# A change to a kernel

A Trainium2 kernel in raw Bass. Each change is traced through the code before it is run; then its result is given, and at the end why.

## The inputs

From the reference program:

~~~python
kernel_name = 'mk_macaron_d1_jaxref_r4_4f53df'
_drawn_inputs = setup_inputs
def setup_inputs(seed: int=0):
    np.random.seed(seed)
    _w = jnp.asarray
    def _L0_attn_setup():
        import jax, jax.numpy as jnp
        import numpy as np
        B, S, D, H, R = (8, 256, 256, 8, 32)
        DH = D // H
        def _lowrank(xh, U, V, b):
            t = jnp.einsum('bshd,hrd->bshr', xh, V)
            return jnp.einsum('bshr,hdr->bshd', t, U) + b
        key = jax.random.key(seed)
        ks = jax.random.split(key, 10)
        p = lambda k, shape: jax.random.normal(k, shape, dtype=jnp.float32) * 0.02
        return {'x': jax.random.normal(ks[0], (B, S, D), dtype=jnp.float32), 'Uq': p(ks[1], (H, DH, R)), 'Vq': p(ks[2], (H, R, DH)), 'bq': p(ks[3], (H, DH)), 'Uk': p(ks[4], (H, DH, R)), 'Vk': p(ks[5], (H, R, DH)), 'bk': p(ks[6], (H, DH)), 'Uv': p(ks[7], (H, DH, R)), 'Vv': p(ks[8], (H, R, DH)), 'bv': p(ks[9], (H, DH))}
    _L0_attn_in = _L0_attn_setup()
    def _L0_ffn_setup():
        import math
        import jax, jax.numpy as jnp
        import numpy as np
        B, T, D = (4, 1024, 256)
        H = 16
        HD = D // H
        CAP = int(1024 * 0.125)
        DFF = int(D * 4 * 2 / 3)
        EPS = 1e-06
        def rmsnorm(x, g):
            return x * jax.lax.rsqrt(jnp.mean(x * x, axis=-1, keepdims=True) + EPS) * g
        key = jax.random.key(seed)
        ks = jax.random.split(key, 9)
        s = lambda k, shape: jax.random.normal(k, shape, jnp.float32) * 0.02
        return {'x': jax.random.normal(ks[0], (B, T, D), jnp.float32), 'w_router': s(ks[1], (D,)), 'W_qkv': s(ks[2], (3 * D, D)), 'W_out': s(ks[3], (D, D)), 'g1': jnp.ones((D,), jnp.float32), 'g2': jnp.ones((D,), jnp.float32), 'W1': s(ks[4], (DFF, D)), 'W2': s(ks[5], (DFF, D)), 'W3': s(ks[6], (D, DFF))}
    _L0_ffn_in = _L0_ffn_setup()
    _d = {'L0_attn_x': _L0_attn_in['x'], 'L0_attn_Uq': _L0_attn_in['Uq'], 'L0_attn_Vq': _L0_attn_in['Vq'], 'L0_attn_bq': _L0_attn_in['bq'], 'L0_attn_Uk': _L0_attn_in['Uk'], 'L0_attn_Vk': _L0_attn_in['Vk'], 'L0_attn_bk': _L0_attn_in['bk'], 'L0_attn_Uv': _L0_attn_in['Uv'], 'L0_attn_Vv': _L0_attn_in['Vv'], 'L0_attn_bv': _L0_attn_in['bv'], 'L0_ffn_w_router': _L0_ffn_in['w_router'], 'L0_ffn_W_qkv': _L0_ffn_in['W_qkv'], 'L0_ffn_W_out': _L0_ffn_in['W_out'], 'L0_ffn_g1': _L0_ffn_in['g1'], 'L0_ffn_g2': _L0_ffn_in['g2'], 'L0_ffn_W1': _L0_ffn_in['W1'], 'L0_ffn_W2': _L0_ffn_in['W2'], 'L0_ffn_W3': _L0_ffn_in['W3']}
    _x0 = _d['L0_attn_x']
    _d['L0_attn_x'] = jax.random.normal(jax.random.fold_in(jax.random.key(seed), 1), (8, 2048, 256), dtype=_x0.dtype)
    del _x0
    return _d
def setup_inputs(seed=0):
    import zlib
    import numpy as np
    out = dict(_drawn_inputs(seed))
    spreads = {'L0_ffn_g1': (1.0, 0.6), 'L0_ffn_g2': (1.0, 0.6)}
    factors = {'L0_attn_Uq': 8.0,
     'L0_attn_Vq': 8.0,
     'L0_attn_bq': 8.0,
     'L0_attn_Uk': 8.0,
     'L0_attn_Vk': 8.0,
     'L0_attn_Uv': 8.0,
     'L0_attn_Vv': 8.0,
     'L0_attn_bv': 4.111,
     'L0_ffn_w_router': 8.0,
     'L0_ffn_W_qkv': 8.0,
     'L0_ffn_W_out': 8.0,
     'L0_ffn_W1': 8.0,
     'L0_ffn_W2': 8.0,
     'L0_ffn_W3': 8.0}
    for name, (base, spread) in spreads.items():
        noise = np.random.default_rng([zlib.crc32(name.encode()), seed]).standard_normal(out[name].shape)
        drawn = base * np.exp(spread * noise) if base else spread * noise
        out[name] = jnp.asarray(drawn.astype(out[name].dtype))
    for name, factor in factors.items():
        out[name] = (out[name] * factor).astype(out[name].dtype)
    return out
~~~

## The kernel

This version passes the check below. Parts that the changes do not touch are left out, as marked.

~~~python
from contextlib import ExitStack, contextmanager
import concourse.bass as bass
from concourse import mybir
P = 128
F32 = mybir.dt.float32
F32R = mybir.dt.float32r
U32 = mybir.dt.uint32
I32 = mybir.dt.int32
ALU = mybir.AluOpType
ACT = mybir.ActivationFunctionType
AX = mybir.AxisListType
B, S, D = 8, 2048, 256
T = S // P
H, DH = 8, 32
HG = P // DH
NG = H // HG
CAP = 128
FH, FD = 16, 16
DFF = 682
DFF_HALF = DFF // 2
DFF_TILES = (DFF + P - 1) // P
LN_EPS = 1e-5
RMS_EPS = 1e-6
LOWEST = -3.0e38
class Chain:
    def __init__(self, engine, semaphore, base=0):
        self.engine, self.semaphore, self.base, self.n = engine, semaphore, base, 0
    def step(self, instruction):
        self.n += 1
        instruction.then_inc(self.semaphore, 1)
        self.engine.wait_ge(self.semaphore, self.base + self.n)
        return instruction
@contextmanager
def cleared_semaphores(nc):
    used = []
    yield used
    nc.clear_and_free_semaphores(used)
# ... lines 38 to 47 stand in the diff
        def sb(name, shape, dt=F32):
            return ctx.enter_context(nc.sbuf_tensor(f"{tag}_{name}", shape, dt))
        def sem(name):
            handle = nc.alloc_semaphore(f"{tag}_{name}")
            used.append(handle)
            return handle
        xb = sb("x", [P, NBUF, TG, D])
        ab = sb("add", [P, NBUF, TG, D]) if adding else None
        yb = sb("y", [P, NBUF, TG, D])
        w = sb("w", [P, D])
        wsum = sb("wsum", [P, 1])
        junk = sb("junk", [P, 4, D])
        stats = sb("stats", [P, NBUF, TG, 6])
        sm = sb("small", [P, NBUF, 12, TG])
        sall = sb("sall", [P, GROUPS, TG])
        sT = sb("sT", [P, P])
        ones = sb("ones", [P, P])
        ident = sb("ident", [P, P])
        pt = ctx.enter_context(nc.psum_tensor(f"{tag}_pt", [P, P], F32))
        pw = ctx.enter_context(nc.psum_tensor(f"{tag}_pw", [P, 512], F32))
        w_in = sem("w_in")
        w_copied = sem("w_copied")
        x_in = [sem(f"x_in{i}") for i in range(NBUF)]
        a_in = [sem(f"a_in{i}") for i in range(NBUF)]
        added = sem("added")
        dve_own = sem("dve_own")
        var_ready = sem("var_ready")
        std_ready = sem("std_ready")
# ... lines 76 to 82 stand in the diff
        transposed = sem("transposed")
        sT_done = sem("sT_done")
        s_out = sem("s_out")
# ... lines 86 to 106 stand in the diff
            pool.wait_ge(id_ready, 1)
# ... lines 108 to 188 stand in the diff
            pe.wait_ge(scores_done, GROUPS)
            nc.tensor.transpose(pt[:], sall[:].rearrange("p b t -> p (b t)"), ident[:]).then_inc(transposed, 1)
class FfnWeights:
    COUNT = 8 * 16
    def __init__(self, nc, tag, ctx, w_qkvT, w_outT, g1, g2, w1T, w2T, w3T):
        NC = D // P
        def sb(name, shape):
            return ctx.enter_context(nc.sbuf_tensor(f"{tag}_{name}", shape, F32))
        self.sources = (w_qkvT, w_outT, w1T, w2T, w3T, g1, g2)
        self.tiles = (sb("wqkv", [P, NC, 3 * D]), sb("wout", [P, NC, D]), sb("w1", [P, NC, DFF]),
                      sb("w2", [P, NC, DFF]), sb("w3", [P, DFF_TILES, D]), sb("gain", [P, 2, NC]))
        used = ctx.enter_context(cleared_semaphores(nc))
        self.loaded = nc.alloc_semaphore(f"{tag}_loaded")
        used.append(self.loaded)
    def load(self, queue):
        w_qkvT, w_outT, w1T, w2T, w3T, g1, g2 = self.sources
        wqkv, wout, w1, w2, w3, gain = self.tiles
        full = DFF // P
        queue.dma_start(wqkv[:], w_qkvT.rearrange("(c p) n -> p c n", p=P)).then_inc(self.loaded, 16)
        queue.dma_start(wout[:], w_outT.rearrange("(c p) n -> p c n", p=P)).then_inc(self.loaded, 16)
        queue.dma_start(w1[:], w1T.rearrange("(c p) n -> p c n", p=P)).then_inc(self.loaded, 16)
        queue.dma_start(w2[:], w2T.rearrange("(c p) n -> p c n", p=P)).then_inc(self.loaded, 16)
        queue.dma_start(w3[:, 0:full, :], w3T[0:full * P, :].rearrange("(c p) n -> p c n", p=P)
                        ).then_inc(self.loaded, 16)
        queue.dma_start(w3[0:DFF - full * P, full, :], w3T[full * P:DFF, :]).then_inc(self.loaded, 16)
        queue.dma_start(gain[:, 0, :], g1).then_inc(self.loaded, 16)
        queue.dma_start(gain[:, 1, :], g2).then_inc(self.loaded, 16)
def pick_tokens(nc, tag, scores, picked, weights):
    QUARTERS = 4
    Q = B * QUARTERS
    L = S // QUARTERS
    with ExitStack() as ctx:
        used = ctx.enter_context(cleared_semaphores(nc))
        def sb(name, shape, dt=F32):
            return ctx.enter_context(nc.sbuf_tensor(f"{tag}_{name}", shape, dt))
        def sem(name):
            handle = nc.alloc_semaphore(f"{tag}_{name}")
            used.append(handle)
            return handle
# ... lines 228 to 241 left out
        junk = sb("junk", [P, 4, (QUARTERS - 1) * CAP])
        before = sb("before", [P, 2, Q])
# ... lines 244 to 249 left out
        own_done = sem("own")
# ... lines 251 to 264 left out
        def _(sp):
            sp.dma_start(sc[:], scores.rearrange("(q t) p -> q (t p)", q=Q)).then_inc(loaded, 16)
            weights.load(sp)
# ... lines 268 to 285 left out
        def _(dve):
            nc.vector.memset(before[:], 0.0).then_inc(zeroed, 1)
            own = Chain(dve, own_done)
            dve.wait_ge(loaded, 16)
            for r in range(CAP // 8):
                eight = slice(8 * r, 8 * r + 8)
# ... lines 292 to 305 left out
            for b in range(B):
                first, end = b * QUARTERS, (b + 1) * QUARTERS
                for q in range(first, end):
                    for side, lists, op in ((0, (first, q), ALU.is_ge), (1, (q + 1, end), ALU.is_gt)):
# ... lines 310 to 313 left out
                        nc.vector.tensor_scalar(
                            junk[:, n % 4, 0:(lists[1] - lists[0]) * CAP],
                            all_top[:, lists[0]:lists[1], :].rearrange("p q c -> p (q c)"), topT[:, q:q + 1], None,
                            op, ALU.add, accum_out=before[:, side, q:q + 1]).then_inc(counted, 1)
# ... lines 318 to 344 left out
def routed_ffn(nc, tag, x, add, picked, weights, y):
    adding = add is not None
    NB = 4
    ROUNDS = B // NB
# ... lines 349 to 352 left out
    with ExitStack() as ctx:
# ... lines 354 to 356 left out
        def sem(name):
            handle = nc.alloc_semaphore(f"{tag}_{name}")
            used.append(handle)
            return handle
        wqkv, wout, w1, w2, w3, gain = weights.tiles
# ... lines 362 to 371 left out
        ads = sb("ads", [P, B, D]) if adding else None
        stats = sb("stats", [P, B, 6])
        sm = sb("small", [P, ROUNDS, 16, NB])
# ... lines 375 to 395 left out
        x_in = [sem(f"x_in{b}") for b in range(B)]
        rows_ready = sem("rows_ready")
        dve_own = sem("dve_own")
        var_ready = sem("var_ready")
        std_ready = sem("std_ready")
# ... lines 401 to 413 left out
        scores_done = sem("scores_done")
# ... lines 415 to 438 left out
        stats_done = sem("stats_done")
# ... lines 440 to 454 left out
        def _(pool):
            for i in range(ROUNDS):
                for b in range(i * NB, i * NB + NB):
                    rows = bass.IndirectOffsetOnAxis(ap=picked[:, b:b + 1], axis=0)
                    nc.gpsimd.indirect_dma_start(out=xs[:, b, :], out_offset=None, in_=x, in_offset=rows
                                                 ).then_inc(x_in[b], 16)
                    if adding:
                        nc.gpsimd.indirect_dma_start(out=ads[:, b, :], out_offset=None, in_=add, in_offset=rows
                                                     ).then_inc(x_in[b], 16)
            own = Chain(pool, consts)
# ... lines 465 to 475 left out
            for i in range(ROUNDS):
                for b in range(i * NB, i * NB + NB):
                    if adding:
                        pool.wait_ge(x_in[b], 32)
                        nc.gpsimd.tensor_tensor(xs[:, b, :], xs[:, b, :], ads[:, b, :], ALU.add
                                                ).then_inc(rows_ready, 1)
            for i in range(ROUNDS):
                def at(s):
                    return i * NB + s + 1
                for s in range(NB):
                    pool.wait_ge(recip_done, at(s))
                    nc.gpsimd.tensor_tensor(
                        att[:, s, DVE_HEADS:FH], att[:, s, DVE_HEADS:FH],
                        rowsum[:, s, DVE_HEADS:FH].unsqueeze(2).to_broadcast([P, FH - DVE_HEADS, P]),
                        ALU.mult).then_inc(pool_probs_done, 1)
                for s in range(NB):
                    pool.wait_ge(row_done, at(s))
                    nc.gpsimd.indirect_dma_start(
                        out=y, out_offset=bass.IndirectOffsetOnAxis(ap=picked[:, at(s) - 1:at(s)], axis=0),
# ... lines 495 to 497 left out
        def _(dve):
            dve.wait_ge(consts, 6)
            own = Chain(dve, dve_own)
            own.step(nc.vector.tensor_reduce(parity[:], head_of[:].rearrange("p (a two) -> p two a", two=2),
                                             AX.X, ALU.add))
            dve.wait_ge(weights_in, WEIGHTS)
            def c(i, n):
                return sm[:, i, n, :]
            def newton(i, r, var, scratch, out, done):
                own.step(nc.vector.tensor_tensor(c(i, scratch), c(i, r), c(i, r), ALU.mult))
                own.step(nc.vector.tensor_tensor(c(i, scratch), c(i, scratch), c(i, var), ALU.mult))
                own.step(nc.vector.tensor_scalar(c(i, scratch), c(i, scratch), -0.5, 1.5, ALU.mult, ALU.add))
                nc.vector.tensor_tensor(c(i, out), c(i, r), c(i, scratch), ALU.mult).then_inc(done, 1)
                dve.wait_ge(done, i + 1)
            for i in range(ROUNDS):
                now = slice(i * NB, (i + 1) * NB)
                for s in range(NB):
                    if adding:
                        dve.wait_ge(rows_ready, i * NB + s + 1)
                    else:
                        dve.wait_ge(x_in[i * NB + s], 16)
                    nc.vector.bn_stats(stats[:, i * NB + s, :], xs[:, i * NB + s, :]).then_inc(stats_done, 1)
                dve.wait_ge(stats_done, (i + 1) * NB)
                me, m2e, mo, m2o = (stats[:, now, n] for n in (1, 2, 4, 5))
                own.step(nc.vector.tensor_tensor(c(i, 0), me, mo, ALU.add))
                own.step(nc.vector.tensor_tensor(c(i, 1), me, mo, ALU.subtract))
                own.step(nc.vector.tensor_tensor(c(i, 2), m2e, m2o, ALU.add))
                own.step(nc.vector.scalar_tensor_tensor(c(i, 1), c(i, 1), 0.25, c(i, 1), ALU.mult, ALU.mult))
                own.step(nc.vector.scalar_tensor_tensor(c(i, 2), c(i, 2), 1.0 / D, c(i, 1), ALU.mult, ALU.add))
                nc.vector.tensor_scalar(c(i, 3), c(i, 2), LN_EPS, None, ALU.add).then_inc(var_ready, 1)
                dve.wait_ge(std_ready, i + 1)
                own.step(nc.vector.reciprocal(c(i, 5), c(i, 4)))
                newton(i, 5, 3, 6, 7, rstd_ready)
                own.step(nc.vector.tensor_tensor(c(i, 8), c(i, 2), c(i, 7), ALU.mult))
                own.step(nc.vector.tensor_tensor(c(i, 8), c(i, 8), c(i, 7), ALU.mult))
                own.step(nc.vector.scalar_tensor_tensor(c(i, 10), c(i, 0), -0.5, c(i, 7), ALU.mult, ALU.mult))
                nc.vector.tensor_scalar(c(i, 8), c(i, 8), RMS_EPS, None, ALU.add).then_inc(ms_ready, 1)
                dve.wait_ge(rms_ready, i + 1)
                own.step(nc.vector.reciprocal(c(i, 5), c(i, 9)))
                newton(i, 5, 8, 6, 11, scale_ready)
            for i in range(ROUNDS):
                def at(s):
                    return i * NB + s + 1
                for s in range(NB):
                    for g in range(NC):
                        if s == 0 and g == 0:
                            dve.wait_ge(qk_done, i + 1)
                        last = nc.vector.tensor_tensor(
                            kspread[:, s, g],
                            ps[:, BANK_K + g, s * P:(s + 1) * P].unsqueeze(1).to_broadcast([P, GH, P]),
                            head_of[:].unsqueeze(2).to_broadcast([P, GH, P]), ALU.mult)
                    last.then_inc(spread_done, 1)
                def mask(s):
                    dve.wait_ge(scores_done, at(s))
# ... lines 552 to 555 left out
                    own.step(nc.vector.tensor_reduce(rowmax[:, s], att[:, s], AX.X, ALU.max, negate=True))
                    nc.vector.tensor_scalar(rowmax[:, s], rowmax[:, s], ATT_SCALE, None, ALU.mult).then_inc(max_done, 1)
                def normalize(s):
                    dve.wait_ge(exp_done, at(s))
                    nc.vector.reciprocal(rowsum[:, s], rowsum[:, s]).then_inc(recip_done, 1)
                    dve.wait_ge(recip_done, at(s))
                    nc.vector.tensor_tensor(
                        att[:, s, 0:DVE_HEADS], att[:, s, 0:DVE_HEADS],
                        rowsum[:, s, 0:DVE_HEADS].unsqueeze(2).to_broadcast([P, DVE_HEADS, P]),
                        ALU.mult).then_inc(dve_probs_done, 1)
# ... lines 566 to 571 left out
                for s in range(NB):
                    o = ps[:, BANK_O + s % 2, :].rearrange("p (g two t) -> p two g t", g=NC, two=2)
                    dve.wait_ge(pv_done, at(s))
                    own.step(nc.vector.tensor_scalar(odd[:, s % 2], o[:, 1], parity[:, 1:2], None, ALU.mult))
                    nc.vector.scalar_tensor_tensor(oT[:, :, s, :], o[:, 0], parity[:, 0:1], odd[:, s % 2],
                                                   ALU.mult, ALU.add).then_inc(oT_done, 1)
                for s in range(NB):
# ... lines 579 to 582 left out
                    own.step(nc.vector.tensor_tensor_reduce(out=sq[:, s, :], in0=xr[:, s, :], in1=xr[:, s, :],
                                                            scale=1.0, scalar=0.0, op0=ALU.mult, op1=ALU.add,
                                                            accum_out=sm[:, i, 12, s:s + 1]))
                nc.vector.tensor_scalar(c(i, 13), c(i, 12), 1.0 / D, RMS_EPS, ALU.mult, ALU.add).then_inc(ms2_ready, 1)
                dve.wait_ge(std2_ready, i + 1)
                own.step(nc.vector.reciprocal(c(i, 5), c(i, 14)))
                newton(i, 5, 13, 6, 15, r2_ready)
                def gate(f):
# ... lines 591 to 593 left out
                    own.step(nc.vector.scalar_tensor_tensor(act1[0:m, f % 2], sig[0:m, f % 2], 1.0,
                                                            ps[0:m, bank_up(f, 0), :], ALU.add, ALU.mult))
                    nc.vector.scalar_tensor_tensor(gatedT[0:m, f].rearrange("p s t -> p (s t)"), act1[0:m, f % 2], 0.5,
                                                   ps[0:m, bank_up(f, 1), :], ALU.mult, ALU.mult
                                                   ).then_inc(gated_done, 1)
                def final_row(s):
# ... lines 600 to 603 left out
                    nc.vector.scalar_tensor_tensor(row[:, s, :], proc[:, s, :], 0.5, xs[:, at(s) - 1, :],
                                                   ALU.mult, ALU.add).then_inc(row_done, 1)
# ... lines 606 to 610 left out
        def _(act):
            act.wait_ge(weights_in, WEIGHTS)
            def norms(i):
                act.wait_ge(var_ready, i + 1)
                nc.scalar.activation(sm[:, i, 4, :], sm[:, i, 3, :], ACT.Sqrt).then_inc(std_ready, 1)
                act.wait_ge(ms_ready, i + 1)
                nc.scalar.activation(sm[:, i, 9, :], sm[:, i, 8, :], ACT.Sqrt).then_inc(rms_ready, 1)
                act.wait_ge(scale_ready, i + 1)
                for s in range(NB):
                    nc.scalar.activation(xh[:, i * NB + s, :], xs[:, i * NB + s, :], ACT.Identity, scale=sm[:, i, 7, s:s + 1],
                                         bias=sm[:, i, 10, s:s + 1]).then_inc(xh_done, 1)
                for s in range(NB):
                    act.wait_ge(xh_done, i * NB + s + 1)
                    nc.scalar.activation(hn[:, i * NB + s, :], xh[:, i * NB + s, :], ACT.Copy, scale=sm[:, i, 11, s:s + 1]
                                         ).then_inc(hn_done, 1)
            norms(0)
            for i in range(ROUNDS):
# ... lines 628 to 630 left out
                for g in range(NC):
                    nc.scalar.activation(hT[:, g].rearrange("p s t -> p (s t)"), ps[:, BANK_H + g, :], ACT.Copy,
                                         scale=gain[:, 0, g:g + 1]).then_inc(hT_done, 1)
# ... lines 634 to 641 left out
                for s in range(NB):
                    act.wait_ge(max_done, at(s))
                    for h in range(FH):
                        last = nc.scalar.activation(att[:, s, h], att[:, s, h], ACT.Exp, scale=ATT_SCALE,
                                                    bias=rowmax[:, s, h:h + 1], accum_out=rowsum[:, s, h:h + 1])
                    last.then_inc(exp_done, 1)
                for s in range(NB):
                    for half in range(2):
                        act.wait_ge(probs_turned, (i * NB + s) * 2 + half + 1)
                        if s >= 2 and half == 0:
                            act.wait_ge(pv_done, at(s - 2))
                        nc.scalar.copy(attT[:, s % 2, half * GH:(half + 1) * GH].rearrange("p (b h) t -> p b (h t)", b=2),
                                       ps[:, BANK_PT:BANK_PT + 2, :]).then_inc(probsT_copied, 1)
                act.wait_ge(ms2_ready, i + 1)
                nc.scalar.activation(sm[:, i, 14, :], sm[:, i, 13, :], ACT.Sqrt).then_inc(std2_ready, 1)
                act.wait_ge(r2_ready, i + 1)
                for s in range(NB):
                    nc.scalar.activation(hn[:, at(s) - 1, :], xr[:, s, :], ACT.Copy, scale=sm[:, i, 15, s:s + 1]
                                         ).then_inc(h2_done, 1)
                act.wait_ge(h2_turned, i + 1)
                for g in range(NC):
                    nc.scalar.activation(hT[:, g].rearrange("p s t -> p (s t)"), ps[:, BANK_H2 + g, :], ACT.Copy,
                                         scale=gain[:, 1, g:g + 1]).then_inc(h2T_done, 1)
                for f in range(DFF_TILES):
# ... lines 666 to 669 left out
                    nc.scalar.activation(sig[0:m, f % 2], ps[0:m, bank_up(f, 0), :], ACT.Tanh, scale=0.5
                                         ).then_inc(tanh_done, 1)
        @block.tensor
        def _(pe):
            pe.wait_ge(weights_in, WEIGHTS)
            pe.wait_ge(consts, 6)
            for i in range(ROUNDS):
# ... lines 677 to 701 left out
                for s in range(NB):
# ... lines 703 to 710 left out
                    last.then_inc(scores_done, 1)
                for s in range(NB):
                    pe.wait_ge(dve_probs_done, at(s))
                    pe.wait_ge(pool_probs_done, at(s))
                    for half in range(2):
                        if s > 0 or half > 0:
                            pe.wait_ge(probsT_copied, (i * NB + s) * 2 + half)
                        for j in range(GH):
                            last = nc.tensor.transpose(ps[:, BANK_PT + j // 4, (j % 4) * P:(j % 4 + 1) * P],
                                                       att[:, s, half * GH + j, :], ident[:])
                        last.then_inc(probs_turned, 1)
                    for half in range(2):
                        pe.wait_ge(probsT_copied, (i * NB + s) * 2 + half + 1)
                        if s >= 2 and half == 0:
                            pe.wait_ge(oT_done, at(s - 2))
                        for j in (0, 2, 4, 6, 1, 3, 5, 7):
                            h = half * GH + j
                            pair = j // 2
                            base = (half * 2 + j % 2) * P
                            ch = half * P + pair * 2 * FD
# ... lines 731 to 770 left out
def project(nc, tag, x, lowrank, biases, v_bias, qk, v_dram):
    with ExitStack() as ctx:
# ... lines 773 to 775 left out
        def sem(name):
            handle = nc.alloc_semaphore(f"{tag}_{name}")
            used.append(handle)
            return handle
        NQ = 4
        TQ = T // NQ
# ... lines 782 to 788 left out
        xb = sb("x", [P, 2, T, D])
        stats = sb("stats", [P, 2, T, 6])
        sm = sb("small", [P, 2, 8, T])
# ... lines 792 to 803 left out
        x_in = [sem(f"x_in{k}") for k in range(2)]
        stats_done = sem("stats_done")
        dve_own = sem("dve_own")
        var_ready = sem("var_ready")
        std_ready = sem("std_ready")
        affine_ready = sem("affine_ready")
# ... lines 810 to 821 left out
        OWN = 10
# ... lines 823 to 830 left out
        def _(sp):
# ... lines 832 to 840 left out
            def load(i, k):
                src = x[bass.ds((i * 2 + k) * S, S), :].rearrange("(t p) d -> p t d", p=P)
                sp.dma_start(xb[:, k], src).then_inc(x_in[k], 16)
            def store(i, k, n):
                at = (i * 2 + k) * NQ + n + 1
                tok = slice(n * TQ * P, (n + 1) * TQ * P)
                dst = qk[bass.ds(i * 2 + k, 1)].rearrange("a part g c s -> part c (a g) s")
# ... lines 848 to 852 left out
                sp.dma_start(v_dram[bass.ds((i * 2 + k) * S + n * TQ * P, TQ * P), :]
                             .rearrange("(t p) d -> p t d", p=P), v[:, n % 2]).then_inc(v_out[n % 2], 16)
            load(0, 0)
            load(0, 1)
            with sp.Fori(0, B // 2 - 1) as i:
                for k in range(2):
                    for n in range(NQ):
                        store(i, k, n)
                    load(i + 1, k)
# ... lines 862 to 867 left out
        def _(dve):
# ... lines 869 to 873 left out
            def statistics(k, loads, tiles):
                dve.wait_ge(x_in[k], loads * 16)
                for t in tiles:
                    nc.vector.bn_stats(stats[:, k, t, :], xb[:, k, t, :]).then_inc(stats_done, 1)
            def variances(b, k, first_batch=False):
                own = Chain(dve, dve_own, b * OWN)
                c = [sm[:, k, n, :] for n in range(8)]
                dve.wait_ge(stats_done, (b + 1) * T)
                if not first_batch:
                    dve.wait_ge(xh_done, (b - 1) * T)
                me, m2e, mo, m2o = (stats[:, k, :, n] for n in (1, 2, 4, 5))
                own.step(nc.vector.tensor_tensor(c[0], me, mo, ALU.add))
                own.step(nc.vector.tensor_tensor(c[1], me, mo, ALU.subtract))
                own.step(nc.vector.tensor_tensor(c[2], m2e, m2o, ALU.add))
                own.step(nc.vector.scalar_tensor_tensor(c[1], c[1], 0.25, c[1], ALU.mult, ALU.mult))
                own.step(nc.vector.tensor_scalar(c[2], c[2], 1.0 / D, LN_EPS, ALU.mult, ALU.add))
                nc.vector.tensor_tensor(c[3], c[1], c[2], ALU.add).then_inc(var_ready, 1)
            def scales(b, k):
                own = Chain(dve, dve_own, b * OWN + 5)
                c = [sm[:, k, n, :] for n in range(8)]
                dve.wait_ge(std_ready, b + 1)
                own.step(nc.vector.reciprocal(c[5], c[4]))
                own.step(nc.vector.tensor_tensor(c[6], c[5], c[5], ALU.mult))
                own.step(nc.vector.tensor_tensor(c[6], c[6], c[3], ALU.mult))
                own.step(nc.vector.tensor_scalar(c[6], c[6], -0.5, 1.5, ALU.mult, ALU.add))
                own.step(nc.vector.tensor_tensor(c[6], c[5], c[6], ALU.mult))
                nc.vector.scalar_tensor_tensor(c[7], c[0], -0.5, c[6], ALU.mult, ALU.mult
                                               ).then_inc(affine_ready, 1)
            statistics(0, 1, range(T))
            variances(0, 0, first_batch=True)
            scales(0, 0)
            def pair(i, last_pair=False):
                for k in range(2):
                    b = i * 2 + k
                    for n in range(NQ):
# ... lines 909 to 916 left out
                        for m in range(2 * NG):
                            dve.wait_ge(hi_done, at * 4 + m + 1)
                            nc.vector.scalar_tensor_tensor(
                                lo[:, n % 2, m], pqk[:, m, :], bias[:, m // NG, m % NG:m % NG + 1],
                                hi[:, n % 2, m].bitcast(F32), ALU.add, ALU.subtract).then_inc(lo_done, 1)
# ... lines 922 to 927 left out
                        if k == 0 or not last_pair:
                            if n < 2:
                                statistics(1 - k, i + 1 + k, range(n * T // 2, (n + 1) * T // 2))
# ... lines 931 to 934 left out
            with dve.Fori(0, B // 2 - 1) as i:
# ... lines 936 to 938 left out
        def _(act):
            act.wait_ge(factors_in, FACTORS)
            def roots(b, k):
                act.wait_ge(var_ready, b + 1)
                nc.scalar.activation(sm[:, k, 4, :], sm[:, k, 3, :], ACT.Sqrt).then_inc(std_ready, 1)
            def normal(b, k, n):
                if n == 0:
                    act.wait_ge(affine_ready, b + 1)
                for t in range(n * TQ, (n + 1) * TQ):
                    nc.scalar.activation(xb[:, k, t, :], xb[:, k, t, :], ACT.Identity,
                                         scale=sm[:, k, 6, t:t + 1], bias=sm[:, k, 7, t:t + 1]).then_inc(xh_done, 1)
            roots(0, 0)
            normal(0, 0, 0)
            def pair(i, last_pair=False):
                for k in range(2):
                    b = i * 2 + k
                    for n in range(NQ):
# ... lines 956 to 961 left out
                        elif k == 0 or not last_pair:
# ... lines 963 to 970 left out
            with act.Fori(0, B // 2 - 1) as i:
# ... lines 972 to 974 left out
        def _(pe):
# ... lines 976 to 984 left out
            def turn(b, k, n):
                for t in range(TQ):
                    if t == 0 or n == 0:
                        pe.wait_ge(xh_done, b * T + n * TQ + TQ)
                    for g in range(NG):
                        last = nc.tensor.transpose(pT[:, g, t * P:(t + 1) * P],
                                                   xb[:, k, n * TQ + t, g * P:(g + 1) * P], ident[:])
                last.then_inc(turned, 1)
            turn(0, 0, 0)
            def pair(i, last_pair=False):
                for k in range(2):
                    b = i * 2 + k
                    for n in range(NQ):
# ... lines 998 to 1005 left out
                        elif k == 0 or not last_pair:
# ... lines 1007 to 1014 left out
            with pe.Fori(0, B // 2 - 1) as i:
# ... lines 1016 to 1027 left out
def score_banks(tiles, per_cyc):
    users = [w for j in range(tiles) for w in ((j, "m") if j == TURN_MAX_IN * per_cyc + 1 else (j,))]
    order, last, laps = list(range(RINGS)), {}, []
    for lap in range(3):
        bank, after = {}, {}
# ... lines 1033 to 1045 left out
def attend(nc, tag, qk, v_dram, out):
# ... lines 1047 to 1053 left out
    HI_AT = (0, DH, 2 * DH, 3 * DH)
    SHIFT_AT = (3 * DH, 3 * DH, 3 * DH, 2 * DH)
    LAST_ROW = (3 * DH + 1, 3 * DH + 1, 3 * DH + 1, 4 * DH)
# ... lines 1057 to 1072 left out
    with ExitStack() as ctx:
# ... lines 1074 to 1078 left out
        def sem(name):
            handle = nc.alloc_semaphore(f"{tag}_{name}")
            used.append(handle)
            return handle
# ... lines 1083 to 1132 left out
        def _(sp):
            def load_q(b, un):
                g, u, k = un // NU, un % NU, un % NQB
                src = qk[bass.ds(b, 1)].rearrange("a part g (h d) s -> part g d (a h) s", h=HG)
                cols = slice(u * UQ, (u + 1) * UQ)
                for to, first, end in HI_ROWS:
                    sp.dma_start(qs[to:to + DH, k, first:end].bitcast(F32), src[0, g, :, first:end, cols]
                                 ).then_inc(q_in[k], 16)
                for to, first, end in Q_LO_ROWS:
                    sp.dma_start(qs[to:to + DH, k, first:end].bitcast(F32), src[1, g, :, first:end, cols]
                                 ).then_inc(q_in[k], 16)
                for to, first, end in K_LO_ROWS:
                    sp.dma_start(qs[to:to + DH, k, first:end].bitcast(F32), src[0, g, :, first:end, cols]
                                 ).then_inc(q_in[k], 16)
            K_PIECES = [(part, *piece) for part, rows in ((0, HI_ROWS), (0, Q_LO_ROWS), (1, K_LO_ROWS)) for piece in rows]
            def load_k(b, g, pieces):
                src = qk[bass.ds(b, 1)].rearrange("a part g (h d) s -> part g d (a h) s", h=HG)
                for part, to, first, end in pieces:
                    sp.dma_start(ks[to:to + DH, g, first:end].bitcast(F32), src[part, NG + g, :, first:end]
                                 ).then_inc(k_in[g], 16)
            def load_v(b, g, half):
                first = half * NC // 2
                sp.dma_start(v[:, g, first:first + NC // 2],
                             v_dram[bass.ds(b * S + first * P, S // 2), g * P:(g + 1) * P]
# ... lines 1157 to 1168 left out
            def store(unit, b, un):
# ... lines 1170 to 1172 left out
                sp.dma_start(out[bass.ds(b * S + u * UQ, UQ), g * P:(g + 1) * P].rearrange("(t p) c -> p t c", p=P),
# ... lines 1174 to 1180 left out
            def batch(b, first_batch=False, last=False):
                for un in range(BU):
# ... lines 1183 to 1195 left out
                    elif ahead:
# ... lines 1197 to 1199 left out
                    elif not first_batch:
# ... lines 1201 to 1203 left out
                    elif ahead:
# ... lines 1205 to 1212 left out
            with sp.Fori(0, B // 2 - 1) as pair:
# ... lines 1214 to 1219 left out
        def _(pool):
# ... lines 1221 to 1259 left out
            with pool.Fori(0, B // 2 - 1) as pair:
# ... lines 1261 to 1264 left out
        def _(dve):
            odd_one = slice(SHIFT_AT[HG - 1], SHIFT_AT[HG - 1] + DH)
            nc.vector.memset(ks[odd_one, :, HG - 1].bitcast(F32), 0.0).then_inc(zero_rows, 1)
            nc.vector.memset(qs[odd_one, :, HG - 1].bitcast(F32), 0.0).then_inc(zero_rows, 1)
            def part_max_of(unit, n, first_unit=False):
# ... lines 1270 to 1273 left out
                nc.vector.reduce_max(part_max[:, 0:HG - 1, t, c], ps_max[:, 0:HG - 1], AX.X).then_inc(three_max_done, 1)
                dve.wait_ge(max_copied, unit * FOURS + n + 1)
                nc.vector.reduce_max(part_max[:, HG - 1:HG, t, c], max_copy[:, n % 2:n % 2 + 1], AX.X).then_inc(part_max_done, 1)
                if n == FOURS - 1:
# ... lines 1278 to 1281 left out
                    nc.vector.tensor_reduce(neg_max[:], part_max[:].rearrange("p h t c -> p (h t) c"), AX.X, ALU.max,
                                            negate=True).then_inc(neg_max_done, 1)
            def invert(unit):
                dve.wait_ge(z_turned, unit + 1)
                nc.vector.reciprocal(rz[:], ps_close.rearrange("p (t h d) -> p t h d", t=QT, h=HG)[:, :, :, 0]
# ... lines 1287 to 1291 left out
            def batch(b, first_batch=False, last=False):
                def normalize(prev, un_close):
# ... lines 1294 to 1298 left out
                    nc.vector.tensor_tensor(
                        o[:, k], ps_close.rearrange("p (t h d) -> p t h d", t=QT, h=HG),
                        rz[:].unsqueeze(3).to_broadcast([P, QT, HG, DH]), ALU.mult).then_inc(o_done, 1)
# ... lines 1302 to 1316 left out
            with dve.Fori(0, B // 2 - 1) as pair:
# ... lines 1318 to 1321 left out
        def _(act):
# ... lines 1323 to 1337 left out
            def batch(b, first_batch=False, last=False):
                for un in range(BU):
# ... lines 1340 to 1362 left out
                    for j in range(TILES):
# ... lines 1364 to 1367 left out
                        nc.scalar.activation(probs[:, c % RING, h], ps_s[:, BANK[j]], ACT.Exp, scale=SCALE
# ... lines 1369 to 1383 left out
            with act.Fori(0, B // 2 - 1) as pair:
# ... lines 1385 to 1388 left out
        def _(pe):
            def scores_for_max(unit, un, n, first_unit=False):
# ... lines 1391 to 1394 left out
                for h in range(HG):
                    rows = slice(HI_AT[h], HI_AT[h] + DH)
                    last = nc.tensor.matmul(ps_max[:, h], qs[rows, un % NQB, h, t * P:(t + 1) * P],
                                            ks[rows, un % BU // NU, h, c * 512:(c + 1) * 512], start=True, stop=True)
# ... lines 1399 to 1412 left out
            def batch(b, first_batch=False, last=False):
                for un in range(BU):
# ... lines 1415 to 1449 left out
                    def after_last(w):
# ... lines 1451 to 1458 left out
                        elif x == "z":
# ... lines 1460 to 1464 left out
                    def score(j):
                        c, h = divmod(j, HG)
                        rows = slice(0, LAST_ROW[h])
# ... lines 1468 to 1516 left out
def macaron_block(nc, x, qU, qVt, qb, kU, kVt, kb, vU, vVt, vb, w_router, w_qkvT, w_outT, g1, g2, w1T, w2T, w3T,
# ... lines 1518 to 1521 left out
    qk = nc.dram_tensor("qk_parts", [B, 2, 2 * NG, P, S], F32).ap()
    v_dram = nc.dram_tensor("v_tokens", [B * S, D], F32).ap()
    ffn_weights = (w_qkvT, w_outT, g1, g2, w1T, w2T, w3T)
    with nc.sbuf_tensor("picked", [P, B], U32) as picked:
# ... lines 1526 to 1565 left out
~~~

## The check

Each version is built for the chip and then run in the instruction-level simulator with its race detector on. The run must end, and the outputs must be finite and agree with the reference within bounds. A version can fail by a data race, a semaphore race, a deadlock, NaN or inf, wrong values, a read of memory that it has not written, or a refusal by the build. The simulator fills memory that was never written with NaN and refuses most reads of bytes that still belong to an earlier tile. The race detector takes semaphore waits and drains, with what follows from them, as order. Queue order serves between TensorE's matmuls and transposes, except in the row-tile case below; on another engine it does not order a compute instruction's write after an earlier compute instruction's read, whatever the distance. It also counts as data races, when nothing orders them, two engines on one PSUM bank and 32-partition quadrant, reads included; two matmuls from different row tiles of one tiling mode into one bank and quadrant; and two Pool instructions in which different Q7 cores both read or both write the same 16 partitions, the cores being counted from each operand's start partition. A wait on an engine's compute instruction covers its earlier compute instructions. Most reads of SBUF or PSUM bytes last written under another tensor's name are refused, padding included.

## Change 1, to the kernel above

~~~diff
--- before.py
+++ after.py
@@ -38,10 +38,11 @@
     nc.all_engine_barrier()
 def score_pass(nc, tag, x, add, w_router, y, scores):
     adding = add is not None
-    TG = T // 2
-    GROUPS = B * T // TG
-    NBUF = 4
+    TG = T
+    GROUPS = B
+    NBUF = 3
     ROWS = TG * P
+    HALF = TG // 2
     OWN = 14
     with ExitStack() as ctx:
         used = ctx.enter_context(cleared_semaphores(nc))
@@ -76,7 +77,7 @@
         affine_ready = sem("affine_ready")
         products_done = sem("products_done")
         stats_done = sem("stats_done")
-        y_done = sem("y_done")
+        y_half_done = sem("y_half_done")
         y_out = [sem(f"y_out{i}") for i in range(NBUF)]
         id_ready = sem("id_ready")
         scores_done = sem("scores_done")
@@ -86,21 +87,23 @@
         block = ctx.enter_context(nc.Block())
         @block.sync
         def _(sp):
+            def load(b, half):
+                k = b % NBUF
+                rows = slice(b * ROWS + half * HALF * P, b * ROWS + (half + 1) * HALF * P)
+                tiles = slice(half * HALF, (half + 1) * HALF)
+                sp.dma_start(xb[:, k, tiles], x[rows, :].rearrange("(t p) d -> p t d", p=P)).then_inc(x_in[k], 16)
+                if adding:
+                    sp.dma_start(ab[:, k, tiles], add[rows, :].rearrange("(t p) d -> p t d", p=P)
+                                 ).then_inc(a_in[k], 16)
+            load(0, 0)
             sp.dma_start(w[:], w_router.partition_broadcast(P)).then_inc(w_in, 16)
-            def load(i, k):
-                b = NBUF * i + k
-                src = x[bass.ds(b * ROWS, ROWS), :].rearrange("(t p) d -> p t d", p=P)
-                sp.dma_start(xb[:, k], src).then_inc(x_in[k], 16)
-                if adding:
-                    src = add[bass.ds(b * ROWS, ROWS), :].rearrange("(t p) d -> p t d", p=P)
-                    sp.dma_start(ab[:, k], src).then_inc(a_in[k], 16)
-            for k in range(NBUF):
-                load(0, k)
-            with sp.Fori(1, GROUPS // NBUF) as i:
-                for k in range(NBUF):
-                    sp.wait_ge(products_done, ((i - 1) * NBUF + k + 1) * TG)
-                    sp.wait_ge(y_done, (i - 1) * NBUF + k + 1)
-                    load(i, k)
+            load(0, 1)
+            for b in range(1, GROUPS):
+                if b >= NBUF:
+                    sp.wait_ge(products_done, (b - NBUF + 1) * TG)
+                    sp.wait_ge(y_half_done, (b - NBUF + 1) * 2)
+                load(b, 0)
+                load(b, 1)
         @block.gpsimd
         def _(pool):
             nc.gpsimd.memset(ones[:], 1.0).then_inc(id_ready, 1)
@@ -108,81 +111,119 @@
             nc.gpsimd.affine_select(out=ident[:], in_=ones[:], compare_op=ALU.is_equal, fill=0.0, base=0,
                                     pattern=[[-1, P]], channel_multiplier=1).then_inc(id_ready, 1)
             if adding:
-                with pool.Fori(0, GROUPS // NBUF) as i:
-                    for k in range(NBUF):
-                        pool.wait_ge(x_in[k], i * 16 + 16)
-                        pool.wait_ge(a_in[k], i * 16 + 16)
-                        for q in range(TG // 4):
-                            t4 = slice(4 * q, 4 * q + 4)
-                            last = nc.gpsimd.tensor_tensor(xb[:, k, t4], xb[:, k, t4], ab[:, k, t4], ALU.add)
-                            last.then_inc(added, 1)
+                for b in range(GROUPS):
+                    k = b % NBUF
+                    for q in range(TG // 4):
+                        loads = (b // NBUF * 2 + q // (HALF // 4) + 1) * 16
+                        pool.wait_ge(x_in[k], loads)
+                        pool.wait_ge(a_in[k], loads)
+                        t4 = slice(4 * q, 4 * q + 4)
+                        nc.gpsimd.tensor_tensor(xb[:, k, t4], xb[:, k, t4], ab[:, k, t4], ALU.add).then_inc(added, 1)
         @block.vector
         def _(dve):
             dve.wait_ge(w_in, 16)
-            own = Chain(dve, dve_own)
-            own.step(nc.vector.reduce_sum(wsum[:], w[:], AX.X))
+            nc.vector.reduce_sum(wsum[:], w[:], AX.X).then_inc(dve_own, 1)
             dve.wait_ge(w_copied, 1)
-            with dve.Fori(0, GROUPS // NBUF) as i:
-                own = Chain(dve, dve_own, i * NBUF * OWN + 1)
-                for k in range(NBUF):
-                    if not adding:
-                        dve.wait_ge(x_in[k], i * 16 + 16)
-                    v = [sm[:, k, n, :] for n in range(12)]
-                    for t in range(TG):
-                        if adding and t % 4 == 0:
-                            dve.wait_ge(added, (i * NBUF + k) * (TG // 4) + t // 4 + 1)
-                        nc.vector.bn_stats(stats[:, k, t, :], xb[:, k, t, :]).then_inc(stats_done, 1)
-                        if t >= 4:
-                            dve.wait_ge(products_done, (i * NBUF + k) * TG + t - 3)
-                        nc.vector.tensor_tensor_reduce(out=junk[:, t % 4, :], in0=pw[:, 0:D], in1=xb[:, k, t, :],
-                                                       scale=1.0, scalar=0.0, op0=ALU.mult, op1=ALU.add,
-                                                       accum_out=v[11][:, t:t + 1]).then_inc(products_done, 1)
-                    dve.wait_ge(stats_done, (i * NBUF + k + 1) * TG)
-                    dve.wait_ge(products_done, (i * NBUF + k + 1) * TG)
-                    me, m2e, mo, m2o = (stats[:, k, :, n] for n in (1, 2, 4, 5))
-                    own.step(nc.vector.tensor_tensor(v[0], me, mo, ALU.add))
-                    own.step(nc.vector.tensor_tensor(v[1], me, mo, ALU.subtract))
-                    own.step(nc.vector.tensor_tensor(v[2], m2e, m2o, ALU.add))
-                    own.step(nc.vector.scalar_tensor_tensor(v[3], v[1], 0.25, v[1], ALU.mult, ALU.mult))
-                    own.step(nc.vector.tensor_scalar(v[4], v[2], 1.0 / D, LN_EPS, ALU.mult, ALU.add))
+            def affine_step(b, n):
+                k = b % NBUF
+                own = b * OWN + 1
+                v = [sm[:, k, m, :] for m in range(12)]
+                me, m2e, mo, m2o = (stats[:, k, :, m] for m in (1, 2, 4, 5))
+                if n == 0:
+                    dve.wait_ge(stats_done, (b + 1) * TG)
+                    nc.vector.tensor_tensor(v[0], me, mo, ALU.add).then_inc(dve_own, 1)
+                elif n == 1:
+                    nc.vector.tensor_tensor(v[1], me, mo, ALU.subtract).then_inc(dve_own, 1)
+                elif n == 2:
+                    nc.vector.tensor_tensor(v[2], m2e, m2o, ALU.add).then_inc(dve_own, 1)
+                elif n == 3:
+                    dve.wait_ge(dve_own, own + 2)
+                    nc.vector.scalar_tensor_tensor(v[3], v[1], 0.25, v[1], ALU.mult, ALU.mult).then_inc(dve_own, 1)
+                elif n == 4:
+                    dve.wait_ge(dve_own, own + 3)
+                    nc.vector.tensor_scalar(v[4], v[2], 1.0 / D, LN_EPS, ALU.mult, ALU.add).then_inc(dve_own, 1)
+                elif n == 5:
+                    dve.wait_ge(dve_own, own + 5)
                     nc.vector.tensor_tensor(v[5], v[3], v[4], ALU.add).then_inc(var_ready, 1)
-                    dve.wait_ge(std_ready, i * NBUF + k + 1)
-                    own.step(nc.vector.reciprocal(v[7], v[6]))
-                    own.step(nc.vector.tensor_tensor(v[8], v[7], v[7], ALU.mult))
-                    own.step(nc.vector.tensor_tensor(v[8], v[8], v[5], ALU.mult))
-                    own.step(nc.vector.tensor_scalar(v[8], v[8], -0.5, 1.5, ALU.mult, ALU.add))
-                    own.step(nc.vector.tensor_tensor(v[9], v[7], v[8], ALU.mult))
-                    own.step(nc.vector.scalar_tensor_tensor(v[10], v[0], 0.5, v[9], ALU.mult, ALU.mult))
-                    own.step(nc.vector.tensor_scalar(v[0], v[9], 0.5, 1.0, ALU.mult, ALU.add))
+                elif n == 6:
+                    dve.wait_ge(std_ready, b + 1)
+                    nc.vector.reciprocal(v[7], v[6]).then_inc(dve_own, 1)
+                elif n == 7:
+                    dve.wait_ge(dve_own, own + 6)
+                    nc.vector.tensor_tensor(v[8], v[7], v[7], ALU.mult).then_inc(dve_own, 1)
+                elif n == 8:
+                    dve.wait_ge(dve_own, own + 7)
+                    nc.vector.tensor_tensor(v[8], v[8], v[5], ALU.mult).then_inc(dve_own, 1)
+                elif n == 9:
+                    dve.wait_ge(dve_own, own + 8)
+                    nc.vector.tensor_scalar(v[8], v[8], -0.5, 1.5, ALU.mult, ALU.add).then_inc(dve_own, 1)
+                elif n == 10:
+                    dve.wait_ge(dve_own, own + 9)
+                    nc.vector.tensor_tensor(v[9], v[7], v[8], ALU.mult).then_inc(dve_own, 1)
+                elif n == 11:
+                    dve.wait_ge(dve_own, own + 10)
+                    nc.vector.scalar_tensor_tensor(v[10], v[0], 0.5, v[9], ALU.mult, ALU.mult).then_inc(dve_own, 1)
+                elif n == 12:
+                    dve.wait_ge(dve_own, own + 11)
+                    nc.vector.tensor_scalar(v[0], v[9], 0.5, 1.0, ALU.mult, ALU.add).then_inc(dve_own, 1)
+                elif n == 13:
+                    dve.wait_ge(dve_own, own + 12)
                     nc.vector.tensor_scalar(v[1], v[10], -0.5, None, ALU.mult).then_inc(affine_ready, 1)
-                    own.step(nc.vector.tensor_tensor(v[2], v[11], v[9], ALU.mult))
-                    own.step(nc.vector.tensor_scalar(v[3], v[10], wsum[:], None, ALU.mult))
-                    nc.vector.tensor_tensor(sall[:, bass.ds(i * NBUF + k, 1), :].rearrange("p a t -> p (a t)"),
-                                            v[2], v[3], ALU.subtract).then_inc(scores_done, 1)
+                elif n == 14:
+                    dve.wait_ge(products_done, (b + 1) * TG)
+                    nc.vector.tensor_tensor(v[2], v[11], v[9], ALU.mult).then_inc(dve_own, 1)
+                elif n == 15:
+                    dve.wait_ge(dve_own, own + 13)
+                    nc.vector.tensor_scalar(v[3], v[10], wsum[:], None, ALU.mult).then_inc(dve_own, 1)
+                elif n == 16:
+                    dve.wait_ge(dve_own, own + 14)
+                    nc.vector.tensor_tensor(sall[:, b, :], v[2], v[3], ALU.subtract).then_inc(scores_done, 1)
+            for b in range(GROUPS):
+                k = b % NBUF
+                for t in range(TG):
+                    if adding and t % 4 == 0:
+                        dve.wait_ge(added, b * (TG // 4) + t // 4 + 1)
+                    elif not adding and t % HALF == 0:
+                        dve.wait_ge(x_in[k], (b // NBUF * 2 + t // HALF + 1) * 16)
+                    nc.vector.bn_stats(stats[:, k, t, :], xb[:, k, t, :]).then_inc(stats_done, 1)
+                    if b > 0:
+                        affine_step(b - 1, 2 * t)
+                    if b > 0 or t >= 4:
+                        dve.wait_ge(products_done, b * TG + t - 3)
+                    nc.vector.tensor_tensor_reduce(out=junk[:, t % 4, :], in0=pw[:, 0:D], in1=xb[:, k, t, :],
+                                                   scale=1.0, scalar=0.0, op0=ALU.mult, op1=ALU.add,
+                                                   accum_out=sm[:, k, 11, t:t + 1]).then_inc(products_done, 1)
+                    if b > 0:
+                        affine_step(b - 1, 2 * t + 1)
+            for n in range(17):
+                affine_step(GROUPS - 1, n)
         @block.scalar
         def _(act):
             act.wait_ge(w_in, 16)
             nc.scalar.copy(pw[:, 0:D], w[:]).then_inc(w_copied, 1)
-            with act.Fori(0, GROUPS // NBUF) as i:
-                for k in range(NBUF):
-                    act.wait_ge(var_ready, i * NBUF + k + 1)
-                    nc.scalar.activation(sm[:, k, 6, :], sm[:, k, 5, :], ACT.Sqrt).then_inc(std_ready, 1)
-                    act.wait_ge(affine_ready, i * NBUF + k + 1)
-                    act.wait_ge(y_out[k], i * 16)
-                    for t in range(TG):
+            for b in range(GROUPS):
+                k = b % NBUF
+                act.wait_ge(var_ready, b + 1)
+                nc.scalar.activation(sm[:, k, 6, :], sm[:, k, 5, :], ACT.Sqrt).then_inc(std_ready, 1)
+                act.wait_ge(affine_ready, b + 1)
+                if b >= NBUF:
+                    act.wait_ge(y_out[k], b // NBUF * 32)
+                for half in range(2):
+                    for t in range(half * HALF, half * HALF + HALF):
                         last = nc.scalar.activation(yb[:, k, t, :], xb[:, k, t, :], ACT.Identity,
                                                     scale=sm[:, k, 0, t:t + 1], bias=sm[:, k, 1, t:t + 1])
-                    last.then_inc(y_done, 1)
-                    act.wait_ge(y_done, i * NBUF + k + 1)
-                    act.dma_start(y[bass.ds((i * NBUF + k) * ROWS, ROWS), :].rearrange("(t p) d -> p t d", p=P),
-                                  yb[:, k]).then_inc(y_out[k], 16)
+                    last.then_inc(y_half_done, 1)
+                    act.wait_ge(y_half_done, 2 * b + half + 1)
+                    rows = slice(b * ROWS + half * HALF * P, b * ROWS + (half + 1) * HALF * P)
+                    act.dma_start(y[rows, :].rearrange("(t p) d -> p t d", p=P),
+                                  yb[:, k, half * HALF:half * HALF + HALF]).then_inc(y_out[k], 16)
             act.wait_ge(transposed, 1)
             nc.scalar.copy(sT[:], pt[:]).then_inc(sT_done, 1)
             act.wait_ge(sT_done, 1)
             act.dma_start(scores, sT[:]).then_inc(s_out, 16)
             act.wait_ge(s_out, 16)
             for k in range(NBUF):
-                act.wait_ge(y_out[k], 16 * GROUPS // NBUF)
+                act.wait_ge(y_out[k], 32 * len(range(k, GROUPS, NBUF)))
         @block.tensor
         def _(pe):
             pe.wait_ge(id_ready, 2)
~~~

### Trace

1. The hunks in order.
 - Constants: `TG` 8→16, `GROUPS` 16→8, `NBUF` 4→3, and new `HALF` = 8. Affects `xb`, `ab`, `yb`, `stats`, `sm`, `sall`.
 - Semaphores: `y_done` becomes `y_half_done`.
 - SP: unrolled half-batch loads. Each buffer k gets two DMAs on `x_in[k]` (and two on `a_in[k]`), and `w` is loaded after the first half.
 - Pool: unrolled adds of four tiles, waiting by half.
 - DVE: `affine_step(b - 1, n)` is interleaved between `bn_stats` and the products of batch b. `Chain` is replaced by explicit `dve_own` counts.
 - ACT: unrolled, with two stores per batch on `y_out[k]` and new final counts.

2. Space. `xb`, `ab` and `yb` take 3·16·256·4 = 49152 bytes each per partition, so 147456. The rest is w 1024, wsum 4, junk 4096, stats 1152, sm 2304, and sall, sT, ones, ident 512 each (2048), so 10628. The sum is 158084 bytes. The FFN weights, if live at the same time, add 6144+2048+5456+5456+6144+16 = 25264, giving 183348. The Trainium skill's SBUF page leaves about 208 KiB, or 212992 bytes. `picked` is tiny. Space closes.

3. Shapes. `sall` is [P, 8, 16], which flattens to 128 columns for the transpose. The old [P, 16, 8] flattened with the same token order, since column = token block of 128. `sall[:, b, :]` is [P, 16], matching v[2] and v[3]. `scores_done` reaches 8 = `GROUPS`, which the PE awaits. Closed.

4. DVE own counts. `own` = 14b+1, after the `wsum` increment. Steps 0 to 4 give own+1..5, steps 6 to 12 give own+6..12, step 14 gives own+13, step 15 gives own+14. The total is 14 = `OWN`.
 - Step 3 reads v[1], written at own+2, and waits for it. Step 4 reads v[2] at own+3. Step 5 waits own+5 for v[3] and v[4].
 - Step 6 waits `std_ready`, steps 7 to 12 each wait for the previous count, and step 13 waits own+12, covering v[10].
 - Step 14 rewrites v[2], whose reader, step 4, was covered by own+5. Step 15 rewrites v[3], whose reader, step 5, is covered through `var_ready`, the ACT square root and `std_ready`. Step 12 rewrites v[0] after step 11, covered by own+11. Step 16 waits own+14.
 All local hazards close.

5. Interleaving. For b=1, t=0 runs steps 0 and 1, t=3 runs 6 and 7, t=8 runs 16. Later n values match no branch. Can step 0 miss statistics? `dve.wait_ge(stats_done, (b + 1) * TG)` asks 16 for batch 0; 17 are issued by then, all on DVE in order, and the sixteenth is covered. Step 14 waits `products_done` ≥ 16, already issued. The tail runs all 17 steps for batch 7.

6. `junk` reuse: at b=1, t=0 the wait is 16−0... the expression gives 16+0−3 = 13, which is product index 12, the previous user of slot 0. At b=0, t=4 it is 1, product 0. Closed.

7. Buffer reuse at b=3, k=0. SP waits `products_done` ≥ 16 and `y_half_done` ≥ 2, so all DVE products and ACT reads of batch 0 are done. `bn_stats` reads of `xb` are earlier DVE instructions, covered by the product waits. Pool's reads of `ab` precede `added`, which DVE awaited before products. Overwriting `sm[:, 0, 0]` in step 0 of batch 3 follows ACT's reads through `y_half_done`, the SP wait and the load. `stats` slot 0 is rewritten after batch 0's steps 0 to 2, covered by later own waits. The v[11] reader, step 14, is covered by own+13. Closed.

8. Stores. ACT's b=3 waits `y_out[0]` ≥ 32, the full total of two issued DMAs; b=6 waits 64, again all. The final waits are 96, 96, 64, equal to 3, 3, 2 batches of two. No partial total is awaited, and ACT issues no further store before its own wait. `y_half_done` waits of 2b+half+1 are all ACT increments in order. Closed.

9. Deadlock? DVE in batch 1 needs `std_ready` ≥ 1, which needs only `var_ready` ≥ 1 from step 5. ACT's copy of batch 0 needs `affine_ready` from step 13 at t=6 of batch 1. DVE in batch 3 needs the load gated on batch 0's copies, already enabled in batch 1. No cycle.

10. Input loads. SP issues with no wait between them:
 `load(0, 0)`, then `w`, then `load(0, 1)`. Both halves carry `.then_inc(x_in[k], 16)` with k=0, on the same semaphore. The consumer in the non-adding form waits `dve.wait_ge(x_in[k], (b // NBUF * 2 + t // HALF + 1) * 16)`, which at b=0, t=0 is 16. Two DMAs totalling 32 may be in flight. Can 16 be reached before the first half has landed? Queue order alone does not exclude it.
 The Trainium skill's DMA page, on why a DMA increments by 16, says two DMAs in flight on one semaphore let a wait pass early, since the later DMA's engine completions fill the count. It also says completion is not FIFO per issuing engine. Nothing orders `load(0, 1)` behind the completion of `load(0, 0)`. So 16 can be met by the increment of either load, unless another wait already orders the waiting engine after the first load.

11. The same recurs at b=3: SP issues `load(3, 0)` and `load(3, 1)` back to back, and the wait for the first half is (1·2+0+1)·16 = 48 while the final total is 64. In the adding form, Pool's waits `x_in[k]` and `a_in[k]` ≥ 16 at q=0 have the same fault on both semaphores. The waits of 32 or 64 for second halves are full totals and sound, because the next load into k is gated on products that follow them.

12. Compared with the old code: one load per slot was in flight, and each wait of i·16+16 equalled everything issued. The printed indirect loads that share `x_in[b]` are awaited at 32, the total. `FfnWeights.COUNT` of 128 is likewise the total of eight. So the partial wait is new with this change.

13. Weighing. Space, shapes, own counts, slot reuse, stores and liveness close. What remains is the half-batch wait on a semaphore shared by two unordered DMAs. It is a property of the program rather than of a rare timing, so a detector that checks which increments can satisfy a wait should meet it at once. The consequence is also a possible unordered read of `xb`, but the wait itself being satisfiable by different increments is the primary form. The residual doubt is whether the detector takes DMAs of one queue as completing in order. The forecast is a semaphore race on `x_in[0]`.

Verdict before the run: it fails with a semaphore race (chance of passing: 17 in 100).

### Result

The version failed with a semaphore race.

~~~text
SemaphoreRace: DVE (I-136) waits for semaphore $104 s1_x_in1 >= 16, which can be met by SP (I-55) (incremented it to 16) and also by SP (I-56) (incremented it to 32): on hardware the wait may pass after either.
~~~

## Trying a fix

Step 10 found this fault, here on buffer 1: I-55 and I-56 are `load(1, 0)` and `load(1, 1)`, and I-136 is the DVE wait for 16 on `s1_x_in1`. Each half needs its own semaphore, in `x_in` and in Pool's `a_in` alike.

~~~diff
--- before.py
+++ after.py
@@ -69,6 +69,6 @@
         w_in = sem("w_in")
         w_copied = sem("w_copied")
-        x_in = [sem(f"x_in{i}") for i in range(NBUF)]
-        a_in = [sem(f"a_in{i}") for i in range(NBUF)]
+        x_in = [[sem(f"x_in{i}_{half}") for half in range(2)] for i in range(NBUF)]
+        a_in = [[sem(f"a_in{i}_{half}") for half in range(2)] for i in range(NBUF)]
         added = sem("added")
         dve_own = sem("dve_own")
@@ -92,8 +92,8 @@
                 rows = slice(b * ROWS + half * HALF * P, b * ROWS + (half + 1) * HALF * P)
                 tiles = slice(half * HALF, (half + 1) * HALF)
-                sp.dma_start(xb[:, k, tiles], x[rows, :].rearrange("(t p) d -> p t d", p=P)).then_inc(x_in[k], 16)
+                sp.dma_start(xb[:, k, tiles], x[rows, :].rearrange("(t p) d -> p t d", p=P)).then_inc(x_in[k][half], 16)
                 if adding:
                     sp.dma_start(ab[:, k, tiles], add[rows, :].rearrange("(t p) d -> p t d", p=P)
-                                 ).then_inc(a_in[k], 16)
+                                 ).then_inc(a_in[k][half], 16)
             load(0, 0)
             sp.dma_start(w[:], w_router.partition_broadcast(P)).then_inc(w_in, 16)
@@ -115,7 +115,8 @@
                     k = b % NBUF
                     for q in range(TG // 4):
-                        loads = (b // NBUF * 2 + q // (HALF // 4) + 1) * 16
-                        pool.wait_ge(x_in[k], loads)
-                        pool.wait_ge(a_in[k], loads)
+                        half = q // (HALF // 4)
+                        loads = (b // NBUF + 1) * 16
+                        pool.wait_ge(x_in[k][half], loads)
+                        pool.wait_ge(a_in[k][half], loads)
                         t4 = slice(4 * q, 4 * q + 4)
                         nc.gpsimd.tensor_tensor(xb[:, k, t4], xb[:, k, t4], ab[:, k, t4], ALU.add).then_inc(added, 1)
@@ -185,5 +186,5 @@
                         dve.wait_ge(added, b * (TG // 4) + t // 4 + 1)
                     elif not adding and t % HALF == 0:
-                        dve.wait_ge(x_in[k], (b // NBUF * 2 + t // HALF + 1) * 16)
+                        dve.wait_ge(x_in[k][t // HALF], (b // NBUF + 1) * 16)
                     nc.vector.bn_stats(stats[:, k, t, :], xb[:, k, t, :]).then_inc(stats_done, 1)
                     if b > 0:
~~~

Each semaphore now has one load in flight. The next load into that half is issued only after `products_done` and `y_half_done`, which follow the DVE or Pool wait, so every count of 16, 32 or 48 is the whole issued total. The pass allocates six more semaphores. The stores are awaited by full totals, and the single-engine counts rise in order. A data race hidden behind the first error, in the interleaved DVE steps, is the remaining risk. Chance of passing: 87 in 100.

The patched version passed the check.

The run confirms that the build and the simulator accept one semaphore per half; the patched version was not run on a chip. The patch cures the fault: each half's wait now counts its own load, and compute on the first half may still overlap the second load. It gives up six semaphores and no part of the change. No run tested the Pool and `a_in` hunk alone, so it is not proven.

## Why change 1 failed

The deciding rule is in the Trainium skill's DMA page: a DMA's engines finish independently, so two DMAs in flight on one semaphore can fill a partial count early. Before the change each slot had one load in flight, and its wait counted all that was issued.

By the skill page a chip would be exposed: `bn_stats` could read tiles of the first half before they land. Not run on a chip.

The trace in hindsight. The forecast of a semaphore race was right, and step 10 decided it. Step 13 is false in one detail: "a semaphore race on `x_in[0]`"; the message names the same wait on the next buffer, at batch 1. The message does not show why slot 0 was not named. The result settles the doubt left in step 13 for these loads: the detector does not take two DMAs of one queue as completing in order. The forecast did not rest on left-out lines; the space sum of step 2 does, since the calls that show what else is live are left out. The patched version passed with the stores, the `dve_own` counts and the interleaving unchanged, which agrees with steps 4, 5 and 8.

To carry over. When DMAs share one semaphore, as the pieces of a split load do here, check every wait against the total of all increments that may by then have been issued on it. Unless what it counts already follows from earlier waits of its engine, a wait below that total is safe only where the increments that it does not count are ordered after the wait, or after the increments that it counts. A semaphore per piece, a wait for the whole total, or such an order removes the fault.
